# A change to a kernel

A Trainium2 kernel in raw Bass. Each change is traced through the code before it is run; then its result is given, and at the end why.

## The inputs

From the reference program:

~~~python
kernel_name = 'mk_gnn_preln_d4_gnn_r16_704b61'
~~~

The reference program's inputs, by name, type and shape:

~~~text
x: float32 [512, 512]
src: int32 [16384]
dst: int32 [16384]
edge_type_2: int32 [16384]
edge_weight: float32 [16384]
node_vec1: float32 [512, 1]
L0_gnn_W_gcn: float32 [2, 512, 512]
L0_gnn_b_gcn: float32 [2, 512]
L0_gnn_W_mlp: float32 [2, 512, 512]
L0_gnn_b_mlp: float32 [2, 512]
L1_gnn_f_w1: float32 [64, 16]
L1_gnn_f_b1: float32 [16]
L1_gnn_f_w2: float32 [16, 16]
L1_gnn_f_b2: float32 [16]
L1_gnn_s1_w: float32 [4, 16, 512]
L1_gnn_s1_b: float32 [4, 512]
L1_gnn_b1_w: float32 [4, 16, 512]
L1_gnn_b1_b: float32 [4, 512]
L1_gnn_wq: float32 [4, 512, 512]
L1_gnn_bq: float32 [4, 512]
L1_gnn_wk: float32 [4, 512, 512]
L1_gnn_bk: float32 [4, 512]
L1_gnn_wv: float32 [4, 512, 512]
L1_gnn_bv: float32 [4, 512]
L1_gnn_wo: float32 [4, 512, 512]
L1_gnn_bo: float32 [4, 512]
L1_gnn_s2_w: float32 [4, 16, 512]
L1_gnn_s2_b: float32 [4, 512]
L1_gnn_b2_w: float32 [4, 16, 512]
L1_gnn_b2_b: float32 [4, 512]
L1_gnn_m_w1: float32 [4, 512, 512]
L1_gnn_m_b1: float32 [4, 512]
L1_gnn_m_w2: float32 [4, 512, 512]
L1_gnn_m_b2: float32 [4, 512]
L2_gnn_W: float32 [512, 512]
L2_gnn_b: float32 [512]
L2_gnn_diffusion_weights: float32 [4]
L3_gnn_basis1: float32 [30, 512, 512]
L3_gnn_att1: float32 [2, 30]
L3_gnn_gate_w1: float32 [2, 512, 1]
L3_gnn_root1: float32 [512, 512]
L3_gnn_bias1: float32 [512]
L3_gnn_basis2: float32 [30, 512, 512]
L3_gnn_att2: float32 [2, 30]
L3_gnn_gate_w2: float32 [2, 512, 1]
L3_gnn_root2: float32 [512, 512]
L3_gnn_bias2: float32 [512]
~~~

## The kernel

This version passes the check below. Parts that the changes do not touch are left out, as marked.

~~~python
from contextlib import ExitStack
import concourse.bass as bass
from concourse import mybir
ALU = mybir.AluOpType
ACT = mybir.ActivationFunctionType
AX = mybir.AxisListType
F32 = mybir.dt.float32
F32R = mybir.dt.float32r
I32 = mybir.dt.int32
I16 = mybir.dt.int16
U8 = mybir.dt.uint8
P = 128
NODES = 512
D = 512
NT = NODES // P
KT = D // P
EDGES = 16384
ET = EDGES // P
BODY = 4
TURNS = ET // BODY
SLOTS = 2 * BODY
HALF = P // 2
HALVES = NODES // HALF
# ... lines 24 to 26 left out
BITS = TURNS.bit_length()
# ... lines 28 to 31 left out
EVICTS = 2
# ... lines 33 to 52 left out
QSLOTS = 3
WINDOW = GROUPS - 1 + STRIP
STEPS = 3
RING = 7
EPS = 1e-5
SCALE = DH ** -0.5
# ... lines 59 to 61 left out
class Tiles:
    def __init__(self, names, base, banks=None):
        self.at = {n: j for j, n in enumerate(names)}
        self.base, self.n, self.banks = base, len(names), banks
        self.end = base + len(names)
    def bank(self, name):
        return self.banks[name] if self.banks else self.at[name] % RING
def l1_order():
    ln = lambda s, t: [("S" + s, t), ("B" + s, t)]
# ... lines 71 to 84 left out
def program(nc, x_d, src_d, dst_d, type_d, w_d, noise_d, l0, l1, l2, l3, out_d, mix_d, ct_d, x_s):
    top = ExitStack()
    with top:
        def sb(name, shape, dt=F32, ctx=top):
            return ctx.enter_context(nc.sbuf_tensor(name, shape, dt))
# ... lines 90 to 100 stand in the diff
        PER = n1.n
        n2 = Tiles([("T", t) for t in range(4)] + [("A", k, t) for k in range(STEPS + 1) for t in range(4)],
                   n1.base + BLOCKS * PER)
        n3 = Tiles([("T", t) for t in range(4)]
                   + [n for l in range(2) for n in [("g", l)] + [("Z", l, r, t) for r in range(2) for t in range(4)]
                      + [("R", l, t) for t in range(4)]], n2.end)
        def highs(names, base):
            return {n: base + j for j, n in enumerate(names)}, base + len(names)
        hi0, e = highs([n for n in n0.at if n[0] in ("T", "V", "Y", "G", "U") or n[:2] == ("H", 0)], 0)
        HI1 = e
        names1 = [n for n in order1 if n[0] in ("Ta", "v", "q", "k", "PT", "PV", "Tb", "M")]
        hi1 = {n: j for j, n in enumerate(names1)}
        PERH = len(names1)
        hi2, e = highs([n for n in n2.at if n[0] == "T" or n[1] < STEPS], HI1 + BLOCKS * PERH)
# ... lines 115 to 120 stand in the diff
        sel = sb("sel", [P, 7, P], F32R)
        stk = sb("stk", [P, NODES], F32R)
        bias_rows = sb("bias_rows", [P, D], F32R)
        rowno = sb("rowno", [P, 1], I32)
# ... lines 125 to 127 left out
        half = sb("half", [P, NT])
        hasedge = sb("hasedge", [P, NT])
        rinv = sb("rinv", [P, NT])
        stats = sb("stats", [P, NT, 6])
        mv = sb("mv", [P, NT, 2])
        ve = sb("ve", [P, NT])
        rstd = sb("rstd", [P, NT])
        pace = sb("pace", [P, 64])
        nmean = sb("nmean", [P, NT])
# ... lines 137 to 153 left out
        wh = [sb(f"wh{s}", [P, KT, D], F32R) for s in range(3)]
# ... lines 155 to 157 left out
        wl = [sb(f"wl{s}", [P, KT, D], F32R) for s in range(3)]
# ... lines 159 to 165 left out
        Araw = sb("Araw", [P, NT, NODES], ctx=unsplit)
# ... lines 167 to 181 left out
        ohd = sb("ohd", [P, SLOTS, 2, P], F32R, ctx=ec2)
# ... lines 183 to 213 left out
        fb1 = sb("fb1", [COND, 1], ctx=ec2)
        fw2 = sb("fw2", [COND, P], ctx=ec2)
        cb = sb("cb", [P, 1], ctx=ec2)
        sil = [sb(f"sil{i}", [COND, NODES], ctx=ec2) for i in range(2)]
        ec2.close()
# ... lines 219 to 227 stand in the diff
        D2 = sb("D2", [P, NODES], ctx=roots)
        diag = sb("diag", [P, NT, P], ctx=roots)
        roots.close()
        hv = sb("hv", [P, 2, D], ctx=ec)
        slope = sb("slope", [P, 2, D], ctx=ec)
# ... lines 233 to 235 left out
        ec.close()
        c1 = ExitStack()
# ... lines 238 to 275 left out
        ring = top.enter_context(nc.psum_tensor("ring", [P, RING, 512], F32))
# ... lines 277 to 282 left out
        x_loaded = sem("x_loaded")
# ... lines 284 to 287 left out
        tile_ready = sem("tile_ready")
        tile_taken = sem("tile_taken")
# ... lines 290 to 293 left out
        ones_ready = sem("ones_ready")
        flags_ready = sem("flags_ready")
        dst_ready = sem("dst_ready")
        src_ready = sem("src_ready")
        vals_ready = sem("vals_ready")
# ... lines 299 to 304 stand in the diff
        ct_stored = sem("ct_stored")
        ct_loaded = sem("ct_loaded")
        att_loaded = sem("att_loaded")
        att_step = sem("att_step")
# ... lines 309 to 315 left out
        deg_step = sem("deg_step")
# ... lines 317 to 324 left out
        weight_hi = sem("weight_hi")
        weight_lo = sem("weight_lo")
        ln_stats = sem("ln_stats")
        ln_mv = sem("ln_mv")
# ... lines 329 to 334 stand in the diff
        xl_ready = sem("xl_ready")
        cond_clear = sem("cond_clear")
        cond_loaded = sem("cond_loaded")
        cond_hi = sem("cond_hi")
# ... lines 339 to 359 left out
        slot = lambda w: (w + 2) % 3
# ... lines 361 to 391 left out
        def pass_quad(k):
            held = mask if k == QSLOTS else quad[:, k, :, :]
            return held[0:QUADS * BASES, :, :]
        @block.sync
        def _(sp):
# ... lines 397 to 420 left out
            vecs = [l0["b_mlp"][0:1], l0["b_gcn"][1:2], l0["b_mlp"][1:2]]
# ... lines 422 to 432 left out
            def load_cond(b, n, ready):
                if ready is not None:
                    sp.wait_ge(cond_ready, ready)
                for k in range(2):
                    w_, b_ = l1[("s", "b")[k] + f"{n + 1}_w"], l1[("s", "b")[k] + f"{n + 1}_b"]
                    for g in range(3):
                        sp.dma_start(craw[32 * g:32 * g + COND, k, :],
                                     w_[bass.ds(b, 1)].rearrange("a c d -> (a c) d")).then_inc(cond_loaded, 16)
                    sp.dma_start(craw[96:98, k, :], b_[bass.ds(b, 1)].broadcast_to([2, D])).then_inc(cond_loaded, 16)
# ... lines 442 to 466 left out
            for g in range(GROUPS, EARLY_SETS * GROUPS):
                if g < PASS_GROUPS:
# ... lines 469 to 471 left out
                    elif g in (8, 10, 12):
                        w = (g - 8) // 2
                        sp.dma_start(wraw[slot(w)][:], weight_source(w)).then_inc(weight_loaded[slot(w)], 16)
# ... lines 475 to 486 left out
            sp.wait_ge(tile_taken, n0.end)
            sp.dma_start(rows(x_s), x[:]).then_inc(x_stored, 16)
            def block_loads(i, nxt, last):
# ... lines 490 to 502 left out
                if last:
                    sp.wait_ge(tile_taken, n1.base + i * PER + n1.at[("PT", HEADS - 1, NT - 1)] + 1)
                    sp.dma_start(x[:], rows(x_s)).then_inc(x_loaded, 16)
# ... lines 506 to 514 left out
            sp.wait_ge(tile_taken, n2.base)
# ... lines 516 to 523 left out
            for t in range(NT):
                sp.wait_ge(tile_taken, n3.base + n3.at[("R", 1, t)] + 1)
# ... lines 526 to 528 left out
        def _(pool):
# ... lines 530 to 586 left out
            def low_weight(w, s):
                pool.wait_ge(weight_hi, w + 1)
                for k in range(KT):
                    last = g.tensor_tensor(wl[s][:, k, :], wraw[s][:, k, :], wh[s][:, k, :].bitcast(F32), ALU.subtract)
                last.then_inc(weight_lo, 1)
            def inverse_root(n, t):
# ... lines 593 to 605 stand in the diff
                pool.wait_ge(adj_step, 2 * j + 1)
                d = both[:, j, j * P:(j + 1) * P]
                g.tensor_tensor(d, d, ident[:], ALU.add).then_inc(adj_step, 1)
            for w in range(3, W1 + 1):
                low_weight(w, slot(w))
            for t in range(NT):
                inverse_root(NT + 2 * t, t)
                inverse_root(NT + 2 * t + 1, t)
            def block_lows(i):
                for j in (1, 2, 3, 4):
                    low_weight(i * 6 + (W1 + j), j % 3)
                for t in range(NT):
                    inverse_root(i * 8 + (12 + t), t)
                for j in (5, 6):
                    low_weight(i * 6 + (W1 + j), j % 3)
                for t in range(NT):
                    inverse_root(i * 8 + (16 + t), t)
            with pool.Fori(0, BLOCKS) as i:
                block_lows(i)
            for t in range(NT):
                inverse_root(44 + t, t)
            for w in (W3, W3 + 1):
                low_weight(w, slot(w))
# ... lines 629 to 633 left out
        def _(act):
            a = nc.scalar
            def load_weight(s, source, freed=None):
                if freed is not None:
                    act.wait_ge(tile_ready, freed)
                act.dma_start(wraw[s][:], source).then_inc(weight_loaded[s], 16)
            def high_weight(s, turn_w):
                act.wait_ge(weight_loaded[s], turn_w * 16 + 16)
                a.activation(wh[s][:], wraw[s][:], ACT.Copy).then_inc(weight_hi, 1)
# ... lines 643 to 647 left out
            def hw(w):
                high_weight(slot(w), w // 3)
# ... lines 650 to 653 left out
            def bank(T, name):
                return ring[:, T.bank(name), :]
            def high(T, base, name, out, func=ACT.Copy, **kw):
                act.wait_ge(tile_ready, base + (T.at[name] + 1))
                src = bank(T, name)
                if len(out.shape) == 3:
                    src = src.rearrange("p (a b) -> p a b", a=out.shape[1])
                a.activation(out, src, func, **kw).then_inc(hi_ready, 1)
            act.drain().then_inc(set_taken, 1)
            act.drain().then_inc(set_stored, STORED)
            act.drain().then_inc(half_act, EVICTS)
# ... lines 665 to 667 left out
            a.activation(ones_r[:], ones[:], ACT.Copy).then_inc(ones_ready, 1)
            act.wait_ge(dst_loaded, 16)
            act.wait_ge(edges_loaded, 48)
            a.activation(efl[:], eint[:], ACT.Copy).then_inc(edges_cast, 1)
            act.wait_ge(tile_ready, pre.base + pre.at["tab"] + 1)
            a.activation(vals[:, :, 1].bitcast(F32R), ring[:, pre.bank("tab"), 3 * P:4 * P], ACT.Copy).then_inc(whi_ready, 1)
# ... lines 674 to 679 stand in the diff
            def same_source(s, n, count):
                act.wait_ge(distance_ready, n + 1)
                a.activation(ohs[:, s, :], ohs[:, s, :].bitcast(F32), ACT.Relu, bias=1.0, scale=-1.0).then_inc(src_ready, count)
            def source_tiles(s, n, turn):
                counts = [ACT_OF[0] + 1] + [b - a for a, b in zip(ACT_OF, ACT_OF[1:])]
                at = lambda u: bass.ds(turn * BODY + u, 1)
                distance(s + ACT_OF[0], n + ACT_OF[0], at(ACT_OF[0]), counts[0])
                for k, u in enumerate(ACT_OF):
                    if k + 1 < len(ACT_OF):
                        distance(s + ACT_OF[k + 1], n + ACT_OF[k + 1], at(ACT_OF[k + 1]), counts[k + 1])
                    same_source(s + u, n + u, counts[k])
            def evict(m, r):
                c = slice(r * HALF, (r + 1) * HALF)
                a.activation(Araw[c, m, :], ring[HALF:P, 2 * r:2 * r + 1, :], ACT.Copy).then_inc(half_act, 1)
                a.activation(CT[1][c, m, :], ring[0:HALF, 2 * r + 1:2 * r + 2, :], ACT.Copy).then_inc(half_act, 1)
            def unit(i, j, word):
# ... lines 696 to 710 stand in the diff
                word = word_of(k)
                for j in range(WORD):
                    with act.If(count > k * WORD + j):
                        unit(k * WORD + j, j, word)
            with act.Fori(0, NT) as m:
                for g in range(2):
                    word = word_of(m * 2 + g)
# ... lines 718 to 723 stand in the diff
                    later_units(k, count)
            with act.If(count > NEXT):
# ... lines 726 to 740 stand in the diff
            for m in range(KT):
                high(n0, n0.base, ("V", m), hb_h[1][:, m, :])
            lw(3)
            act.wait_ge(tile_taken, n0.base + n0.at["z1"] + 1)
            a.activation(sil[0][:], sil[1][:], ACT.Exp, scale=-1.0).then_inc(emb_act, 1)
            for m in range(NT):
                act.wait_ge(deg_step, 7 + m)
                a.activation(An_h[:, m, :], Araw[:, m, :], ACT.Copy).then_inc(deg_act, 1)
            take_set(NT)
            for t in range(NT):
                high(n0, n0.base, ("Y", t), hb_h[0][:, t, :])
# ... lines 752 to 755 left out
            def leak(l, t):
                act.wait_ge(tile_ready, n0.base + n0.at[("H", l, t)] + 1)
                if t >= 2 or l:
                    act.wait_ge(leaky_ready, 4 * l + t - 1)
                a.activation(slope[:, t % 2, :], bank(n0, ("H", l, t)), ACT.Copy, scale=0.01).then_inc(slope_ready, 1)
            for t in range(NT):
                leak(0, t)
                act.wait_ge(leaky_ready, t + 1)
                a.activation(hb_h[1][:, t, :], hv[:, t % 2, :], ACT.Copy).then_inc(hi_ready, 1)
# ... lines 765 to 780 left out
            def block_highs(i, last):
# ... lines 782 to 791 left out
                def exps(h):
                    pr = probs_of[h % 2]
                    for j in range(NT):
                        act.wait_ge(tile_taken, after(("s", h, j)))
# ... lines 796 to 813 left out
                def scale_probs(h):
                    act.wait_ge(rden_ready, i * (2 * HEADS) + (2 * h + 2))
                    pr = probs_of[h % 2]
                    for j in range(NT):
                        a.activation(pr[:, j, :], pr[:, j, :], ACT.Copy, scale=rden[:, h % 2, j:j + 1]).then_inc(probs_ready, 1)
# ... lines 819 to 888 left out
            for l in range(2):
# ... lines 890 to 892 left out
                for r in range(2):
                    for t in range(NT):
                        high(n3, n3.base, ("Z", l, r, t), Z_h[:, r, t, :], ACT.Identity,
                             scale=gate[:, 2 * t + r:2 * t + r + 1])
# ... lines 897 to 907 left out
        def _(dve):
# ... lines 909 to 911 left out
            def bank(T, name):
                return ring[:, T.bank(name), :]
            def ready(T, base, name):
                dve.wait_ge(tile_ready, base + (T.at[name] + 1))
            def taken(T, base, name):
                dve.wait_ge(tile_taken, base + (T.at[name] + 1))
# ... lines 918 to 930 left out
            def norm_stats(src, t, n):
                v.bn_stats(stats[:, t, :], src).then_inc(ln_stats, 1)
                dve.wait_ge(ln_stats, n + 1)
                hold()
                v.bn_aggr(mv[:, t, :], stats[:, t, :]).then_inc(ln_mv, 1)
                dve.wait_ge(ln_mv, n + 1)
                v.tensor_scalar(ve[:, t:t + 1], mv[:, t, 1:2], EPS, None, ALU.add).then_inc(ln_var, 1)
            def normalise(out, src, t, n):
                dve.wait_ge(ln_rstd, n + 1)
                v.tensor_scalar(out, src, mv[:, t, 0:1], rstd[:, t:t + 1], ALU.subtract, ALU.mult).then_inc(ln_xn, 1)
            dve.drain().then_inc(half_dve, EVICTS)
# ... lines 942 to 965 left out
            v.tensor_tensor(turn_hit[:], tile_hit[:].unsqueeze(2).broadcast_to([P, HALVES, TURNS]),
                            turn_of[:, 2, :].unsqueeze(1).broadcast_to([P, HALVES, TURNS]), ALU.mult).then_inc(table_ready, 1)
            v.tensor_copy(half_hit[:], tile_hit[:].unsqueeze(2).broadcast_to([P, HALVES, TURNS])).then_inc(table_ready, 1)
# ... lines 969 to 975 left out
            v.tensor_tensor(vals[:, :, 3], tab[:, 3 * P:4 * P], vals[:, :, 1], ALU.subtract).then_inc(tile_taken, 1)
# ... lines 977 to 981 left out
            v.scalar_tensor_tensor(unit_hit[:, 1:3], hits[:, 0:4:2], 1.0, unit_none[:], ALU.min, ALU.max).then_inc(tile_taken, 1)
# ... lines 983 to 985 left out
            v.scalar_tensor_tensor(unit_first[:], rank[:, 2:4], 1.0, first_code[:], ALU.is_equal, ALU.mult).then_inc(tile_taken, 1)
            dve.wait_ge(unit_step, 4)
            for c in range(2):
                v.tensor_scalar(unit_at[:, c, :], iota[:, 0:UNITS], unit_rank[:, c:c + 1], f(unit_hit[:, c + 1:c + 2]), ALU.is_equal, ALU.mult)
                if c == 0:
                    taken(pre, pre.base, "rank")
                    v.tensor_scalar(unit_code[:], unit_first[:], turn_f[:], None, ALU.add).then_inc(unit_step, 1)
            dve.wait_ge(unit_step, 5)
            v.tensor_tensor(unit_codes[:], unit_code[:].unsqueeze(2).broadcast_to([P, 2, WORD]),
                            unit_scale[:].unsqueeze(1).broadcast_to([P, 2, WORD]), ALU.mult).then_inc(unit_step, 1)
            ready(pre, pre.base, "words")
            v.tensor_copy(words[:], bank(pre, "words")[0:1, 0:WORDS + 1]).then_inc(tile_taken, 1)
            dve.wait_ge(tile_taken, pre.end)
            dve.drain().then_inc(flags_ready, 1)
            def selectors():
                v.tensor_scalar(selv[:, 1, :, :], selv[:, 0, :, :], 0.0, None, ALU.is_ge).then_inc(sel_step, 1)
                dve.wait_ge(sel_step, 1)
                v.scalar_tensor_tensor(sel[:].rearrange("p a b -> p (a b)"), selv[:, 0, :, :].rearrange("p a b -> p (a b)"), 1.0,
                                       selv[:, 1, :, :].rearrange("p a b -> p (a b)"), ALU.is_le, ALU.mult).then_inc(sel_step, 1)
                v.tensor_scalar(rowno[:], rowno[:], 1, None, ALU.bitwise_and).then_inc(sel_step, 1)
                dve.wait_ge(sel_step, 3)
                v.tensor_scalar(minus_odd[:], rowno[:], -1.0, None, ALU.mult).then_inc(sel_step, 1)
                ready(n0, n0.base, "vecs")
                gates = bank(n0, "vecs")[:, 0:4 * KT].rearrange("p (l r k) -> p l k r", l=2, r=2)
                bias = bank(n0, "vecs")[:, 4 * KT:5 * KT].unsqueeze(2).broadcast_to([P, KT, 2])
                v.tensor_copy(gwh[:], gates).then_inc(sel_step, 1)
                v.tensor_copy(bgh[:], bias).then_inc(sel_step, 1)
                dve.wait_ge(sel_step, 6)
                v.tensor_tensor(gwl[:], gates, f(gwh[:]), ALU.subtract).then_inc(sel_step, 1)
                v.tensor_tensor(bgl[:], bias, f(bgh[:]), ALU.subtract).then_inc(tile_taken, 1)
                taken(n0, n0.base, "vecs")
                dve.drain().then_inc(sel_step, 1)
            def bias_of_rows():
                ready(n0, n0.base, "c0")
                v.tensor_tensor(bias_raw[0:2, :], bias_raw[0:2, :], bank(n0, "c0")[0:2, :], ALU.add).then_inc(tile_taken, 1)
# ... lines 1021 to 1023 left out
                v.scalar_tensor_tensor(bias_rows[:], f(bias_rows[:]), minus_odd[:], bias_raw[:], ALU.mult, ALU.add).then_inc(sel_step, 1)
            def angles():
                dve.wait_ge(const_ready, 3)
                dve.wait_ge(small_loaded, 16 * SMALL)
                v.tensor_scalar(noise[:], noise[:], freq[:], 1.0 / PERIOD, ALU.mult, ALU.mult).then_inc(emb_step, 1)
                dve.wait_ge(emb_step, 1)
                v.tensor_scalar(noise[:], noise[:], quarter[:], None, ALU.add).then_inc(emb_step, 1)
                dve.wait_ge(emb_step, 2)
                v.tensor_scalar(rnd[:], noise[:], MAGIC, MAGIC, ALU.add, ALU.subtract).then_inc(emb_step, 1)
                dve.wait_ge(emb_step, 3)
                v.tensor_tensor(noise[:], noise[:], rnd[:], ALU.subtract).then_inc(emb_step, 1)
            def silu_argument():
                ready(n0, n0.base, "z1")
                v.tensor_scalar(sil[1][:], bank(n0, "z1")[0:COND, :], fb1[:], None, ALU.add).then_inc(tile_taken, 1)
            def silu():
                dve.wait_ge(emb_act, 2)
                v.tensor_scalar(sil[0][:], sil[0][:], 1.0, None, ALU.add).then_inc(emb_step, 1)
# ... lines 1041 to 1043 left out
                v.tensor_tensor(sil[0][:], sil[0][:], sil[1][:], ALU.mult).then_inc(emb_step, 1)
            def stack_conditioning():
                xn_c = selv[:, 0, 0:NT, :].rearrange("p a b -> p (a b)")
                ready(n0, n0.base, "z2")
                v.tensor_scalar(xn_c, bank(n0, "z2"), cb[:], None, ALU.add).then_inc(tile_taken, 1)
                taken(n0, n0.base, "z2")
                v.tensor_copy(stk[:], xn_c).then_inc(emb_step, 1)
                dve.wait_ge(emb_step, 8)
                v.scalar_tensor_tensor(stk[:], f(stk[:]), minus_low[:], xn_c, ALU.mult, ALU.add).then_inc(emb_step, 1)
            def split_cond(n, count):
                dve.wait_ge(cond_loaded, count * 128 + 128)
                v.tensor_copy(cond[:, 2 * n:2 * n + 2, :], craw[:]).then_inc(cond_hi, 1)
                dve.wait_ge(cond_hi, count + 1)
                v.scalar_tensor_tensor(cond[:, 2 * n:2 * n + 2, :], f(cond[:, 2 * n:2 * n + 2, :]), minus_loww[:], craw[:],
# ... lines 1058 to 1063 stand in the diff
                return v.scalar_tensor_tensor(out, at.unsqueeze(1).broadcast_to([P, 4, HALF]), dstT[:, e],
                                              vals[:, e, :].rearrange("p a b -> p (a b)").unsqueeze(2).broadcast_to([P, 4, HALF]),
                                              ALU.is_equal, ALU.mult)
            def evict(m, r, done):
                c = slice(r * HALF, (r + 1) * HALF)
                v.tensor_copy(Csum[c, m, :], ring[0:HALF, 2 * r:2 * r + 1, :]).then_inc(half_dve, 1)
                dve.wait_ge(half_act, done * EVICTS + 1)
                v.tensor_tensor(Araw[c, m, :], ring[HALF:P, 2 * r + 1:2 * r + 2, :], Araw[c, m, :], ALU.add).then_inc(half_dve, 1)
# ... lines 1072 to 1077 stand in the diff
                    s = j % 2 * BODY + u
                    e = bass.ds(turn * BODY + u, 1)
                    dve.wait_ge(onehot_used, i * BODY + (u + 1))
                    ins = destination(half, s, e)
# ... lines 1082 to 1094 stand in the diff
                word = word_of(k)
                for j in range(WORD):
                    with dve.If(count > k * WORD + j):
                        unit(k * WORD + j, j, word)
            dve.wait_ge(flags_ready, 1)
            dve.wait_ge(vals_ready, 1)
            with dve.Fori(0, SURE // WORD) as k:
# ... lines 1102 to 1107 stand in the diff
                    later_units(k, count)
            with dve.If(count > NEXT):
# ... lines 1110 to 1147 stand in the diff
            for m in range(NT):
                dve.wait_ge(deg_act, m + 1)
                v.tensor_tensor(An_l[:, m, :], Araw[:, m, :], f(An_h[:, m, :]), ALU.subtract).then_inc(deg_step, 1)
            for t in range(2):
                low_of(("Y", t), hb_l[0][:, t, :], hb_h[0][:, t, :])
            silu()
            for t in range(2, NT):
                low_of(("Y", t), hb_l[0][:, t, :], hb_h[0][:, t, :])
            stack_conditioning()
            def counts(j):
                ready(n0, n0.base, ("C", j))
                C = bank(n0, ("C", j))
                v.tensor_scalar(mask[:, j, :], C, 0.0, NOEDGE, ALU.is_equal, ALU.mult).then_inc(cnt_step, 1)
                v.tensor_scalar(ln_c[:, j, :], C, 1.0, None, ALU.max).then_inc(cnt_step, 1)
                v.reduce_max(rowsum[:, 1, j:j + 1], C, AX.X).then_inc(row_tops, 1)
                v.tensor_tensor(both[:, j, :], C, Csum[:, j, :], ALU.add).then_inc(tile_taken, 1)
            def block_input(t):
                normalise(xl[:, t, :], x[:, t, :], t, NT + 2 * t)
                dve.wait_ge(ln_xn, NT + t + 1)
                v.tensor_scalar(xl[:, t, :], xl[:, t, :], 0.0, None, ALU.max).then_inc(xl_ready, 1)
                dve.wait_ge(xl_ready, t + 1)
                norm_stats(xl[:, t, :], t, NT + 2 * t + 1)
            def leaky(l, t):
                dve.wait_ge(slope_ready, 4 * l + t + 1)
                v.tensor_tensor(hv[:, t % 2, :], bank(n0, ("H", l, t)), slope[:, t % 2, :], ALU.max).then_inc(leaky_ready, 1)
                dve.wait_ge(leaky_ready, 4 * l + t + 1)
            for t in range(NT):
                leaky(0, t)
                dve.wait_ge(hi_ready, hi0[("H", 0, t)] + 1)
                v.tensor_tensor(hb_l[1][:, t, :], hv[:, t % 2, :], f(hb_h[1][:, t, :]), ALU.subtract).then_inc(tile_taken, 1)
# ... lines 1178 to 1190 left out
            for t in range(NT):
                leaky(1, t)
                v.tensor_tensor(x[:, t, :], x[:, t, :], hv[:, t % 2, :], ALU.add).then_inc(tile_taken, 1)
# ... lines 1194 to 1207 left out
            for k in range(STEPS):
                v.tensor_scalar(rdw[:, k, :], rinv[:], dw[:, k + 1:k + 2], None, ALU.mult).then_inc(l2_step, 1)
            with dve.Fori(0, BLOCKS) as i:
# ... lines 1211 to 1217 left out
                def conditioned(s, t):
                    n = i * 8 + (8 + 4 * "ab".index(s) + t)
                    dve.wait_ge(ln_mv, n + 1)
                    ready(n1, b, ("S" + s, t))
                    v.scalar_tensor_tensor(yp[:, t, :], xl[:, t, :], mv[:, t, 0:1], bank(n1, ("S" + s, t)), ALU.subtract,
                                           ALU.mult).then_inc(tile_taken, 1)
                    dve.wait_ge(ln_rstd, n + 1)
                    taken(n1, b, ("S" + s, t))
                    ready(n1, b, ("B" + s, t))
                    v.scalar_tensor_tensor(yp[:, t, :], yp[:, t, :], rstd[:, t:t + 1], bank(n1, ("B" + s, t)), ALU.mult,
                                           ALU.add).then_inc(tile_taken, 1)
# ... lines 1229 to 1233 left out
                def residual(name, t):
                    ready(n1, b, (name, t))
                    v.tensor_tensor(xl[:, t, :], xl[:, t, :], bank(n1, (name, t)), ALU.add).then_inc(tile_taken, 1)
                def masked(h):
                    if h == 1:
                        dve.wait_ge(x_stored, 16)
                    for j in range(NT):
                        ready(n1, b, ("s", h, j))
                        hold()
                        v.tensor_tensor_reduce(out=probs_of[h % 2][:, j, :], in0=bank(n1, ("s", h, j)), in1=mask[:, j, :],
                                               scale=-SCALE, scalar=3e38, op0=ALU.add, op1=ALU.min,
                                               accum_out=nmin[:, h % 2, j:j + 1]).then_inc(tile_taken, 1)
                def inverse_sums(h):
# ... lines 1247 to 1250 left out
                    v.tensor_tensor(rden[:, h % 2, :], rden[:, h % 2, :], hasedge[:], ALU.mult).then_inc(rden_ready, 1)
# ... lines 1252 to 1387 left out
        def _(pe):
            te = nc.tensor
            def begin(T, base, name):
                j = T.at[name]
                if j >= RING or not isinstance(base, int):
                    pe.wait_ge(tile_taken, base + (j - RING + 1))
                elif j == 0:
                    pe.wait_ge(tile_taken, base)
                return ring[:, T.bank(name), :]
            def taken(T, base, name):
                pe.wait_ge(tile_taken, base + (T.at[name] + 1))
            def multiply(out, pairs):
                for n, (l, r) in enumerate(pairs):
                    last = te.matmul(out, l, r, start=n == 0, stop=n == len(pairs) - 1)
                return last
            def three(lh, ll, rh, rl):
                return [(lh, rh), (lh, rl), (ll, rh)]
            def cols(ap, k, m):
                return ap[:, k, m * P:(m + 1) * P]
# ... lines 1407 to 1426 left out
            def mix_groups(count):
                for t, k in early[:count]:
                    mix_group(t, k)
                del early[:count]
# ... lines 1431 to 1433 left out
            transposes(ring[:, pre.bank("tab"), :], [efl[:, 0, :], efl[:, 1, :], efl[:, 2, :], ewt[:]]).then_inc(tile_ready, 1)
# ... lines 1435 to 1445 left out
            last.then_inc(tile_ready, 1)
# ... lines 1447 to 1450 left out
            te.matmul(out[:, 2:4], upto_half[:], unit_hit[:, 1:3], start=True, stop=True).then_inc(tile_ready, 1)
# ... lines 1452 to 1458 left out
            last.then_inc(tile_ready, 1)
            zeros = zero_l[:].unsqueeze(1).broadcast_to([P, NODES // P, P])
            pe.drain().then_inc(onehot_used, SLOTS)
            half_no = pe.alloc_register("half_no")
# ... lines 1463 to 1465 left out
            def unit(i, j, word):
                first = pe.snap((word >> (BITS * j + BITS - 1)) & 1)
                with pe.If(first > 0):
                    done = pe.snap(half_no, min_val=0, max_val=HALVES - 1)
# ... lines 1470 to 1472 left out
                    pe.wait_ge(half_act, done * EVICTS + EVICTS)
                    zero(old[1], False).then_inc(half_ready, 1)
                    pe.wait_ge(half_dve, done * EVICTS + EVICTS)
# ... lines 1476 to 1478 left out
                half = pe.snap(half_no, min_val=0, max_val=HALVES - 1)
                banks = [bass.ds(pe.snap((half & 1) * 2 + b), 1) for b in range(2)]
# ... lines 1481 to 1516 left out
            with pe.If(count > SURE):
                with pe.Fori(SURE // WORD, NEXT // WORD) as k:
                    later_units(k, count)
            with pe.If(count > NEXT):
                with pe.Fori(NEXT // WORD, WORDS) as k:
                    with pe.If(count > k * WORD):
                        later_units(k, count)
            for b in range(2):
# ... lines 1525 to 1537 stand in the diff
            def counts(j):
                transposes(begin(n0, B, ("C", j)), [cols(Csum, m, j) for m in range(NT)]).then_inc(tile_ready, 1)
            def products(lh, ll, m, rh, rl):
                return [p for k in range(KT) for p in three(cols(lh, k, m), cols(ll, k, m), rh[:, k, :], rl[:, k, :])]
            for t in range(NT):
                pe.wait_ge(h0_hi, t + 1)
# ... lines 1544 to 1560 stand in the diff
            s = slot(1)
            pe.wait_ge(weight_lo, 2)
            pe.wait_ge(sel_step, 8)
            multiply(begin(n0, B, "c0")[0:2, :], [p for k in range(KT) for p in three(bgh[:, k, :], bgl[:, k, :], wh[s][:, k, :], wl[s][:, k, :])]
                     ).then_inc(tile_ready, 1)
            mix_groups(1)
            taken(n0, B, ("V", KT - 1))
            for t in range(NT):
                tile0(("Y", t), products(hb_h[1], hb_l[1], t, wh[s], wl[s]))
            pe.wait_ge(emb_step, 7)
            te.matmul(begin(n0, B, "z2"), fw2[:], sil[0][:], start=True, stop=True).then_inc(tile_ready, 1)
            mix_groups(1)
            pe.wait_ge(deg_step, 2 + 3 * NT)
            pe.wait_ge(sel_step, 10)
            taken(n0, B, ("Y", NT - 1))
            for t in range(NT):
                tile0(("H", 0, t), [bias_to_rows(0, bias_rows)] + products(An_h, An_l, t, hb_h[0], hb_l[0]))
            mix_groups(1)
            taken(n0, B, ("H", 0, NT - 1))
            for m in range(KT):
                tile0(("G", m), products(hb_h[1], hb_l[1], m, An_h, An_l))
            mix_groups(1)
# ... lines 1583 to 1596 left out
                tile0(("H", 1, t), [bias_to_rows(3, bias_rows)] + products(hb_h[1], hb_l[1], t, wh[s], wl[s]))
            assert not early
            pe.wait_ge(tile_taken, n1.base)
            pe.wait_ge(emb_step, 9)
            def attention_block(i):
# ... lines 1602 to 1605 left out
                def done(name):
                    taken(n1, b, name)
                def tile(name, pairs):
                    multiply(begin(n1, b, name), pairs).then_inc(tile_ready, 1)
# ... lines 1610 to 1613 left out
                    tile(("S" + s, t), [(stk[:, t * P:(t + 1) * P], cond[:, 2 * n, :])])
                    tile(("B" + s, t), [(stk[:, t * P:(t + 1) * P], cond[:, 2 * n + 1, :])])
                def transpose_rows(s, t):
                    done(("B" + s, t))
                    out = begin(n1, b, ("T" + s, t))
                    transposes(out, [cols(yp, t, k) for k in range(KT)]).then_inc(tile_ready, 1)
# ... lines 1620 to 1629 left out
                def value(t, w):
                    done(("Ta", t))
                    out = begin(n1, b, ("v", t))
                    part(out, [p for k in range(KT) for p in three(cols(yT_h, k, t), cols(yT_l, k, t), w[0][:, k, :], w[1][:, k, :])],
                         first=True)
                    if t == 0:
                        pe.wait_ge(brow_ready, i + 1)
                    part(out, [bias_to_rows(0, brow)], last=True).then_inc(tile_ready, 1)
# ... lines 1638 to 1646 left out
                def probs_T(h):
                    for m in range(NT):
# ... lines 1649 to 1651 left out
                        transposes(out, [cols(probs_of[h % 2], j, m) for j in range(NT)]).then_inc(tile_ready, 1)
                def mean_value(h):
# ... lines 1654 to 1656 left out
                    for m in range(NT):
                        done(("PT", h, m))
                        last = part(out, three(cols(vm_h, m, h), cols(vm_l, m, h), PT_h[:, m, :], PT_l[:, m, :]),
                                    first=m == 0, last=m == NT - 1)
                    last.then_inc(tile_ready, 1)
                def hidden(m, half, w):
# ... lines 1663 to 1667 left out
                    if half:
                        ins.then_inc(tile_ready, 1)
# ... lines 1670 to 1753 left out
            B = n2.base
# ... lines 1755 to 1758 left out
                transposes(begin(n2, B, ("T", t)), [cols(y2, t, k) for k in range(KT)]).then_inc(tile_ready, 1)
# ... lines 1760 to 1776 left out
            B = n3.base
            for t in range(NT):
                pe.wait_ge(y_ready, NT + t + 1)
                transposes(begin(n3, B, ("T", t)), [cols(y3, t, k) for k in range(KT)]).then_inc(tile_ready, 1)
# ... lines 1781 to 1810 left out
                    multiply(begin(n3, B, ("R", l, m)), pairs).then_inc(tile_ready, 1)
# ... lines 1812 to 1841 left out
~~~

## The check

Each version is built for the chip and then run in the instruction-level simulator with its race detector on. The run must end, and the outputs must be finite and agree with the reference within bounds. A version can fail by a data race, a semaphore race, a deadlock, NaN or inf, wrong values, a read of memory that it has not written, or a refusal by the build. The simulator fills memory that was never written with NaN and refuses most reads of bytes that still belong to an earlier tile.

## Change 1, to the kernel above

~~~diff
--- before.py
+++ after.py
@@ -90,11 +90,11 @@
         def sem(name):
             return top.enter_context(nc.semaphore(name))
         pre = Tiles(["tab", "flag", "rank", "words"], 0, {"tab": 4, "flag": 5, "rank": 6, "words": 5})
-        mid = Tiles(["deg"], pre.end)
-        n0 = Tiles([("T", t) for t in range(4)] + ["vecs", ("V", 0), ("V", 1), "dinv", ("V", 2), ("V", 3), "z1", "c0"]
+        n0 = Tiles([("T", t) for t in range(4)] + ["vecs", "deg"] + [("V", m) for m in range(4)] + ["dinv", "z1", "c0"]
                    + [("Y", t) for t in range(4)] + ["z2"] + [("H", 0, t) for t in range(4)] + [("G", t) for t in range(4)]
                    + [("C", 0), ("C", 1), ("U", 0), ("C", 2), ("U", 1), ("C", 3), ("U", 2), ("U", 3)]
-                   + [("H", 1, t) for t in range(4)], mid.end)
+                   + [("H", 1, t) for t in range(4)], pre.end)
+        n0.banks = {n: (j + 4) % RING for n, j in n0.at.items()}
         order1 = l1_order()
         n1 = Tiles(order1, n0.end)
         assert n1.n % RING == 0
@@ -115,6 +115,7 @@
         hi3, e = highs([n for n in n3.at if n[0] in ("T", "Z") or (n[0] == "R" and n[1] == 0)], e)
         x = sb("x", [P, NT, D])
         mask = sb("mask", [P, NT, NODES])
+        xn0 = mask
         adj = sb("adj", [P, NT, NODES], U8)
         ident = sb("ident", [P, P])
         ones = sb("ones", [P, P])
@@ -219,9 +220,6 @@
         An_h = sb("An_h", [P, NT, NODES], F32R, ctx=ec)
         hb_h = [sb(f"hb_h{i}", [P, NT, D], F32R, ctx=ec) for i in range(2)]
         hb_l = [sb("hb_l0", [P, NT, D], F32R, ctx=ec)]
-        first = ExitStack()
-        xn0 = sb("xn0", [P, NT, D], ctx=first)
-        first.close()
         hb_l.append(sb("hb_l1", [P, NT, D], F32R, ctx=ec))
         dg = sb("dg", [P, 4, NT], ctx=ec)
         roots = ExitStack()
@@ -299,6 +297,7 @@
         distance_ready = sem("distance_ready")
         onehot_used = sem("onehot_used")
         half_ready = sem("half_ready")
+        marks_made = sem("marks_made")
         half_act = sem("half_act")
         half_dve = sem("half_dve")
         ct_ready = sem("ct_ready")
@@ -329,6 +328,7 @@
         ln_var = sem("ln_var")
         ln_rstd = sem("ln_rstd")
         ln_xn = sem("ln_xn")
+        mean_step = sem("mean_step")
         h0_hi = sem("h0_hi")
         slope_ready = sem("slope_ready")
         leaky_ready = sem("leaky_ready")
@@ -593,13 +593,18 @@
                 pool.wait_ge(ln_var, n + 1)
                 g.tensor_tensor(rstd[:, t:t + 1], ve[:, t:t + 1], half[:, 0:1], ALU.pow).then_inc(ln_rstd, 1)
             pool.wait_ge(const_ready, 3)
-            for t in range(NT):
-                inverse_root(t, t)
+            pool.wait_ge(ln_var, NT)
+            g.tensor_tensor(rstd[:], ve[:], half[:], ALU.pow).then_inc(ln_rstd, NT)
+            pool.wait_ge(ln_rstd, NT)
+            g.tensor_tensor(nmean[:], mv[:, :, 0], rstd[:], ALU.mult).then_inc(mean_step, 1)
+            pool.wait_ge(mean_step, 1)
+            g.tensor_scalar(nmean[:], nmean[:], -1.0, None, ALU.mult).then_inc(ln_xn, NT)
+            pool.wait_ge(marks_made, 1)
             low_weight(0, slot(0))
+            low_weight(1, slot(1))
             pool.wait_ge(deg_step, 1)
             g.tensor_tensor(dg[:, 2, :], dg[:, 1, :], half[:], ALU.pow).then_inc(deg_pool, 1)
-            for w in (1, 2):
-                low_weight(w, slot(w))
+            low_weight(2, slot(2))
             for j in range(NT):
                 pool.wait_ge(tile_taken, n0.base + n0.at[("C", j)] + 1)
                 g.tensor_scalar(both[:, j, :], both[:, j, :], 1.0, None, ALU.min).then_inc(adj_step, 1)
@@ -674,6 +679,8 @@
             act.wait_ge(flags_ready, 1)
             half_no = act.alloc_register("half_no")
             act.reg_mov(half_no, 0)
+            held = act.alloc_register("held")
+            act.reg_mov(held, 0)
             def distance(s, n, e, count):
                 act.wait_ge(onehot_used, n + 1)
                 a.activation(ohs[:, s, :], iota[:], ACT.Abs, bias=minus_srcT[:, e]).then_inc(distance_ready, count)
@@ -696,15 +703,16 @@
                 turn = act.snap((word >> (BITS * j)) & (TURNS - 1))
                 first = act.snap((word >> (BITS * j + BITS - 1)) & 1)
                 source_tiles(j % 2 * BODY, i * BODY, turn)
-                act.reg_add(half_no, half_no, first)
-                with act.If(first > 0):
-                    done = act.snap(half_no, min_val=0, max_val=HALVES - 1)
+                done = act.snap(half_no, min_val=0, max_val=HALVES - 1)
+                with act.If(act.snap(held, min_val=0, max_val=1) > 0):
                     act.wait_ge(half_ready, done)
                     m = bass.ds(((done + HALVES - 1) >> 1) & (NT - 1), 1)
                     with act.If((done & 1) > 0):
                         evict(m, 0)
                     with act.Else():
                         evict(m, 1)
+                act.reg_add(half_no, half_no, first)
+                act.reg_mov(held, first)
             def word_of(k):
                 return act.value_load(words[0:1, bass.ds(k, 1)])
             def later_units(k, count):
@@ -718,6 +726,7 @@
                     for j in range(WORD):
                         unit(m * (2 * WORD) + (g * WORD + j), j, word)
                 take_set(m)
+            hw(0)
             count = act.value_load(words[0:1, WORDS:WORDS + 1])
             with act.If(count > SURE):
                 with act.Fori(SURE // WORD, NEXT // WORD) as k:
@@ -726,15 +735,17 @@
                 with act.Fori(NEXT // WORD, WORDS) as k:
                     with act.If(count > k * WORD):
                         later_units(k, count)
+            act.wait_ge(ln_xn, NT)
+            for t in range(NT):
+                a.activation(xn0[:, t, :], x[:, t, :], ACT.Relu, bias=nmean[:, t:t + 1], scale=rstd[:, t:t + 1]).then_inc(h0_hi, 1)
+            with act.If(act.snap(held, min_val=0, max_val=1) > 0):
+                act.wait_ge(half_ready, HALVES - 1)
+                evict(slice(NT - 1, NT), 0)
             act.wait_ge(half_ready, HALVES)
             evict(slice(NT - 1, NT), 1)
-            hw(0)
+            for t in range(NT):
+                high(n0, n0.base, ("T", t), hb_h[0][:, :, t * P:(t + 1) * P])
             hw(1)
-            for t in range(NT):
-                act.wait_ge(ln_xn, t + 1)
-                a.activation(xn0[:, t, :], x[:, t, :], ACT.Relu, bias=nmean[:, t:t + 1], scale=rstd[:, t:t + 1]).then_inc(h0_hi, 1)
-            for t in range(NT):
-                high(n0, n0.base, ("T", t), hb_h[0][:, :, t * P:(t + 1) * P])
             act.wait_ge(emb_step, 4)
             a.activation(rnd[:], noise[:], ACT.Sin, scale=TURN).then_inc(emb_act, 1)
             hw(2)
@@ -1058,6 +1069,8 @@
                                        ALU.mult, ALU.add).then_inc(cond_ready, 1)
             half_no = dve.alloc_register("half_no")
             dve.reg_mov(half_no, 0)
+            held = dve.alloc_register("held")
+            dve.reg_mov(held, 0)
             def destination(half, s, e):
                 at = iota[:, bass.ds(half * HALF, HALF)]
                 out = ohd[:, s, :, :].rearrange("p a (b d) -> p (a b) d", b=2)
@@ -1072,6 +1085,7 @@
             def unit(i, j, word):
                 turn = dve.snap((word >> (BITS * j)) & (TURNS - 1))
                 first = dve.snap((word >> (BITS * j + BITS - 1)) & 1)
+                done = dve.snap(half_no, min_val=0, max_val=HALVES - 1)
                 dve.reg_add(half_no, half_no, first)
                 half = dve.snap(half_no, min_val=0, max_val=HALVES - 1)
                 for u in range(BODY):
@@ -1082,13 +1096,14 @@
                     if u not in ACT_OF:
                         ins = v.tensor_scalar(ohs[:, s, :], iota[:], srcT[:, e], None, ALU.is_equal)
                     ins.then_inc(dst_ready, 1)
-                with dve.If(first > 0):
-                    dve.wait_ge(half_ready, half)
-                    m = bass.ds(((half + HALVES - 1) >> 1) & (NT - 1), 1)
-                    with dve.If((half & 1) > 0):
-                        evict(m, 0, half)
+                with dve.If(dve.snap(held, min_val=0, max_val=1) > 0):
+                    dve.wait_ge(half_ready, done)
+                    m = bass.ds(((done + HALVES - 1) >> 1) & (NT - 1), 1)
+                    with dve.If((done & 1) > 0):
+                        evict(m, 0, done)
                     with dve.Else():
-                        evict(m, 1, half)
+                        evict(m, 1, done)
+                dve.reg_mov(held, first)
             def word_of(k):
                 return dve.value_load(words[0:1, bass.ds(k, 1)])
             def later_units(k, count):
@@ -1102,6 +1117,14 @@
                 word = word_of(k)
                 for j in range(WORD):
                     unit(k * WORD + j, j, word)
+            dve.wait_ge(x_loaded, 16)
+            for t in range(NT):
+                v.bn_stats(stats[:, t, :], x[:, t, :]).then_inc(ln_stats, 1)
+            for t in range(NT):
+                dve.wait_ge(ln_stats, t + 1)
+                v.bn_aggr(mv[:, t, :], stats[:, t, :]).then_inc(ln_mv, 1)
+            dve.wait_ge(ln_mv, NT)
+            v.tensor_scalar(ve[:], mv[:, :, 1], EPS, None, ALU.add).then_inc(ln_var, NT)
             count = dve.value_load(words[0:1, WORDS:WORDS + 1])
             with dve.If(count > SURE):
                 with dve.Fori(SURE // WORD, NEXT // WORD) as k:
@@ -1110,38 +1133,34 @@
                 with dve.Fori(NEXT // WORD, WORDS) as k:
                     with dve.If(count > k * WORD):
                         later_units(k, count)
+            dve.drain().then_inc(marks_made, 1)
+            with dve.If(dve.snap(held, min_val=0, max_val=1) > 0):
+                dve.wait_ge(half_ready, HALVES - 1)
+                evict(slice(NT - 1, NT), 0, HALVES - 1)
             dve.wait_ge(half_ready, HALVES)
             evict(slice(NT - 1, NT), 1, HALVES)
-            dve.wait_ge(x_loaded, 16)
-            for t in range(NT):
-                norm_stats(x[:, t, :], t, t)
-            for t in range(NT):
-                dve.wait_ge(ln_rstd, t + 1)
-                v.scalar_tensor_tensor(nmean[:, t:t + 1], mv[:, t, 0:1], -1.0, rstd[:, t:t + 1], ALU.mult, ALU.mult).then_inc(ln_xn, 1)
-            angles()
             def low_of(name, out, hi):
                 low(n0, n0.base, name, hi0[name], out, hi)
-            ready(mid, mid.base, "deg")
-            v.tensor_copy(dg[:, 0, :], bank(mid, "deg")[:, 0:2 * NT:2]).then_inc(tile_taken, 1)
-            taken(mid, mid.base, "deg")
-            v.tensor_scalar(dg[:, 1, :], dg[:, 0, :], 1e-37, None, ALU.max).then_inc(deg_step, 1)
             for t in range(NT):
                 c = slice(t * P, (t + 1) * P)
                 low_of(("T", t), hb_l[0][:, :, c], hb_h[0][:, :, c])
+            angles()
+            selectors()
+            ready(n0, n0.base, "deg")
+            v.tensor_copy(dg[:, 0, :], bank(n0, "deg")[:, 0:2 * NT:2]).then_inc(tile_taken, 1)
+            taken(n0, n0.base, "deg")
+            v.tensor_scalar(dg[:, 1, :], dg[:, 0, :], 1e-37, None, ALU.max).then_inc(deg_step, 1)
             dve.wait_ge(deg_pool, 1)
             v.scalar_tensor_tensor(dg[:, 3, :], dg[:, 0, :], 0.0, dg[:, 2, :], ALU.is_gt, ALU.mult).then_inc(deg_step, 1)
             dve.wait_ge(deg_step, 2)
             for j in range(NT):
                 v.tensor_scalar(diag[:, j, :], ident[:], dg[:, 3, j:j + 1], None, ALU.mult).then_inc(deg_step, 1)
-            selectors()
-            for m in range(2):
+            for m in range(KT):
                 low_of(("V", m), hb_l[1][:, m, :], hb_h[1][:, m, :])
             ready(n0, n0.base, "dinv")
             v.tensor_copy(D2[:], bank(n0, "dinv")).then_inc(tile_taken, 1)
             taken(n0, n0.base, "dinv")
             for m in range(NT):
-                if m >= 2:
-                    low_of(("V", m), hb_l[1][:, m, :], hb_h[1][:, m, :])
                 v.scalar_tensor_tensor(Araw[:, m, :], Araw[:, m, :], dg[:, 3, m:m + 1], D2[:], ALU.mult, ALU.mult).then_inc(deg_step, 1)
             silu_argument()
             bias_of_rows()
@@ -1525,13 +1544,8 @@
                 last = zero(2 + b, False)
             last.then_inc(half_ready, 1)
             mix_groups(1)
-            pe.wait_ge(half_act, EVICTS * (HALVES + 1))
-            pe.wait_ge(half_dve, EVICTS * (HALVES + 1))
-            out = begin(mid, mid.base, "deg")
-            for j in range(NT):
-                last = multiply(out[:, 2 * j:2 * j + 2], [(cols(Araw, m, j), ones[:, 0:2]) for m in range(NT)])
-            last.then_inc(tile_ready, 1)
-            mix_groups(1)
+            pe.wait_ge(half_act, EVICTS * HALVES)
+            pe.wait_ge(half_dve, EVICTS * HALVES)
             B = n0.base
             def tile0(name, pairs):
                 multiply(begin(n0, B, name), pairs).then_inc(tile_ready, 1)
@@ -1544,17 +1558,32 @@
                 transposes(begin(n0, B, ("T", t)), [cols(xn0, t, k) for k in range(KT)]).then_inc(tile_ready, 1)
             pe.wait_ge(small_loaded, 16 * SMALL)
             te.transpose(begin(n0, B, "vecs")[:, 0:VECS * KT], vec_rows[:], ident[0:VECS * KT, 0:VECS * KT]).then_inc(tile_ready, 1)
+            mix_groups(1)
+            s = slot(0)
+            pe.wait_ge(weight_hi, 1)
+            pe.wait_ge(half_act, EVICTS * (HALVES + 1))
+            pe.wait_ge(half_dve, EVICTS * (HALVES + 1))
+            taken(n0, B, ("T", NT - 1))
+            for m in range(KT):
+                out = begin(n0, B, ("V", m))
+                for k in range(KT):
+                    te.matmul(out, cols(wh[s], k, m), hb_h[0][:, k, :], start=k == 0, stop=False)
+                    te.matmul(out, cols(wh[s], k, m), hb_l[0][:, k, :], start=False, stop=False)
+            out = begin(n0, B, "deg")
+            for j in range(NT):
+                last = multiply(out[:, 2 * j:2 * j + 2], [(cols(Araw, m, j), ones[:, 0:2]) for m in range(NT)])
+            last.then_inc(tile_ready, 1)
             pe.wait_ge(weight_lo, 1)
-            taken(n0, B, ("T", NT - 1))
-            s = slot(0)
             for m in range(KT):
-                tile0(("V", m), products(wh[s], wl[s], m, hb_h[0], hb_l[0]))
-                if m == 1:
-                    pe.wait_ge(deg_step, 2 + NT)
-                    out = begin(n0, B, "dinv")
-                    for j in range(NT):
-                        last = te.matmul(out[:, j * P:(j + 1) * P], ones[:], diag[:, j, :], start=True, stop=True)
-                    last.then_inc(tile_ready, 1)
+                out = ring[:, n0.bank(("V", m)), :]
+                for k in range(KT):
+                    last = te.matmul(out, cols(wl[s], k, m), hb_h[0][:, k, :], start=False, stop=k == KT - 1)
+                last.then_inc(tile_ready, 1)
+            pe.wait_ge(deg_step, 2 + NT)
+            out = begin(n0, B, "dinv")
+            for j in range(NT):
+                last = te.matmul(out[:, j * P:(j + 1) * P], ones[:], diag[:, j, :], start=True, stop=True)
+            last.then_inc(tile_ready, 1)
             pe.wait_ge(emb_act, 1)
             te.matmul(begin(n0, B, "z1")[0:COND, :], fw1[:], rnd[:], start=True, stop=True).then_inc(tile_ready, 1)
             mix_groups(1)
~~~

### Trace

**1. The hunks.**
- Tile tables: `mid` goes, `deg` enters `n0` at index 5, the V tiles become contiguous, and `n0.banks` is `(j + 4) % 7`.
- SBUF: `xn0` becomes the same tensor as `mask`, and its own closed allocation goes.
- Semaphores: `marks_made` and `mean_step` are new.
- Pool: batched `rstd`, `nmean` in two ops, a `marks_made` wait, and `low_weight(1)` ahead of `deg_step`.
- ACT and DVE units: a `held` register defers each eviction by one unit, with a tail eviction added.
- ACT: `hw(0)` and the `xn0` activations move ahead of the last evictions.
- DVE: batched statistics move ahead of the optional units. `angles`, `selectors` and `deg` are reordered.
- PE: the T transposes run after 7 evicted halves. V is split around `deg`.

**2. Tile counts and banks.** Old: `mid` 1 and `n0` 37, from base 4, ending at 42. New: 4 + 1 + 1 + 4 + 3 = 13, plus 4, 1, 4, 4, 8 and 4 = 38, also ending at 42. Banks: T0..T3 = 4, 5, 6, 0; vecs 1; deg 2; V0..V3 = 3, 4, 5, 6; dinv 0; z1 1; c0 2. The last tile, j = 37, is in bank 6, and `n1` starts at 0 after `pe.wait_ge(tile_taken, n1.base)`. `begin` waits for tile j − 7, which is still the previous holder of the bank.

**3. First use of the ring by n0.** T0 waits for `tile_taken` 4, so all four `pre` tiles are out of banks 4, 5 and 6. Are banks 0 and 1 free for T3 and vecs? They hold half 6, since `(half & 1) * 2` is 0. `half_act` starts at 2 and gains 2 per half, so `EVICTS * HALVES` = 16 means halves 0..6 are out. `half_dve` is waited for likewise. Half 7 is in banks 2 and 3, and deg and V0 come after the waits for 18.

**4. Deferred eviction, by hand.** `half_no` starts at 0. Suppose unit i is the first transition. ACT builds sources, takes done = 0, finds held 0, then adds 1 and sets held to 1. Unit i+1 builds its sources, takes done = 1, waits for `half_ready` 1 and evicts m = ((1+7)>>1)&3 = 0 with r = 0, which is half 0. In the middle, done = 4 gives m = 5&3 = 1, r = 1, which is half 3. DVE takes `done` before its own `reg_add` and `half` after it, so its destination still uses the new half. Its wait for done = 1 is `half_act` 3, one above the initial 2.

If the final unit is a transition, held stays 1 with half_no = 7. The tail evicts `slice(3, 4)`, r = 0, which is half 6. Otherwise half 6 already left in the following unit.

**5. Can the deferral deadlock?** PE reads `done` for the old half and waits for `done*2 + 2`. For consecutive transitions at i and i+1, PE at i+1 needs half d evicted. ACT does that in unit i+1 after its sources. Those sources need `onehot_used` (i+1)·4+u+1, and with 8 initial credits that asks for PE to have consumed unit i−1 only. PE signals half d at unit i, before it handles unit i+1. There is no cycle. The bank being read is reopened only after that `half_act` and `half_dve` wait.

**6. Layer-norm batch.** `ln_stats`, `ln_mv`, `ln_var`, `ln_rstd` and `ln_xn` each end at 4, as before, so later waits such as `n + 1` with n = 4 keep their meaning. DVE waits between `bn_stats`, `bn_aggr` and `ve`. Pool waits for its own `ln_rstd` before reading `rstd`, and for `mean_step` before rewriting `nmean`. The Trainium skill's page on the GPSIMD engine says consecutive Pool instructions do not synchronise the cores across partitions; these reads stay in-partition and are waited for anyway. All operands are [P, 4] in SBUF, which Pool may touch. ACT's read of `x` follows `x_loaded` through DVE, Pool and `ln_xn`. The removed `norm_stats` calls contained `hold()`, whose body is left out.

**7. ACT's wait for `ln_xn`.** Could it block the last evictions? DVE issues the statistics before its optional units, and Pool needs only them and `const_ready`. DVE's own evictions may wait for ACT, but the statistics precede those that belong to optional units. Earlier ones are fed by ACT before its wait. PE's T transposes wait for `h0_hi` and then meet ACT's output. This closes.

**8. `xn0` on `mask`.** `mask` has the dtype and shape of the old `xn0`. Its `counts` writes wait for tile C, far after the T transposes, so the later side is ordered through PE. On the earlier side, `pass_quad` can return `mask` for `k == QSLOTS`. The loads and readers of that slot are left out. ACT writes `xn0` only after the four `take_set(m)` calls, and a pass slot would be done by then if `take_set` covers it. No printed line contradicts this.

**9. V around deg.** V0 to V3 each start once in separate banks, and deg opens groups only in bank 2. The TensorE writes in bank 2 clear no bits in banks 3 to 6. The wl products come later with `start=False` and finish each group with one `tile_ready`. The order of increments is T, vecs, deg, V, dinv, z1, matching the table. The DVE release order is the same: `low_of` T, `selectors`, deg, V, dinv, z1. PE reads `wh` after `weight_hi` 1, `hb_l` and `hb_h` after T3 is taken, `wl` after `weight_lo` 1, and Araw after 18.

**10. Cross-engine cycle in the new order.** Pool `low_weight(1)` needs `weight_hi` 2. ACT reaches `hw(1)` after the T highs, which need only PE. `deg_step` 1 needs PE's deg, which needs no Pool work beyond the statistics. PE's `weight_lo` 1 needs `marks_made`, given by DVE before its tail waits. dinv needs `deg_step` 6, which is 1 + 1 + 4. An_h waits for 7 + m, and 14 is still 2 + 3·4.

**11. `hw(0)` and wl moved early.** `wh` and `wl` are allocated on `top`. Whether their bytes were held by an earlier closed scope is in left-out lines, as is what precedes the SP load at g = 8. The old `hw(0)` also came before `take_set(NT)`, so that load cannot depend on it. `hb_h[0]` may share closed one-hot storage, but its first write waits for T's `tile_ready`, which follows every edge matmul on PE.

**12. mix_groups.** One call is removed after deg and one added after vecs, so `assert not early` keeps its count.

**13. Weighing.** No printed line yields a fault. The riskiest new access is ACT writing `mask` as `xn0` while a quad pass might still use it; only the order after `take_set(m)` stands for it, with its body unseen. The forecast is a pass, with a data race as the main alternative.

Verdict before the run: it passes the check (chance of passing: 72 in 100).

### Result

The version passed the check. It also gave the right result on a Trainium2 chip.

## Why change 1 passed

A near version failed with a data race:

~~~text
RaceCondition: Single-core race (core 0)
WRITE(xn0) without proper synchronization with prior op READ(ohd) which is PE instruction #417, but this WRITE is only synchronized with PE instructions through #411.
Prior Instruction I-7321 :  PE Matmult out=[dt.float32@ring_set:R[PE_tmp_7308][[3584, 128], [1, 512]]] in=[dt.float32r@ohs_set+3072:[[4096, 128], [1, 512]], dt.float32r@ohd_set+1664:[[2048, 128], [1, 128]]] start_tensor_calc=False stop_tensor_calc=False tile_size=(128, 128) tile_position=(0, 0)  update:S[onehot_used]++1
[cut]
~~~

From that version to this one:

~~~diff
--- before.py
+++ after.py
@@ -116,4 +116,5 @@
         x = sb("x", [P, NT, D])
         mask = sb("mask", [P, NT, NODES])
+        xn0 = mask
         adj = sb("adj", [P, NT, NODES], U8)
         ident = sb("ident", [P, P])
@@ -220,7 +221,4 @@
         hb_h = [sb(f"hb_h{i}", [P, NT, D], F32R, ctx=ec) for i in range(2)]
         hb_l = [sb("hb_l0", [P, NT, D], F32R, ctx=ec)]
-        first = ExitStack()
-        xn0 = sb("xn0", [P, NT, D], ctx=first)
-        first.close()
         hb_l.append(sb("hb_l1", [P, NT, D], F32R, ctx=ec))
         dg = sb("dg", [P, 4, NT], ctx=ec)
~~~

The easiest place to break it is the early ACT write of `xn0`. In the kernel before the change, the `xn0` activations stood after `act.wait_ge(half_ready, HALVES)`. PE raises that count only after the edge matmuls, so the one-hot tiles were finished. The change moves the activations ahead of that wait and leaves `act.wait_ge(ln_xn, NT)`, which orders DVE statistics and Pool arithmetic but not PE's last edge matmuls.

The near version kept `xn0 = sb("xn0", [P, NT, D], ctx=first)`, allocated after `ec2.close()`, while `ohd` belonged to `ec2`. Its message names WRITE(xn0) against READ(ohd) by PE #417, with ACT synchronized only through #411, so the two share bytes. `xn0 = mask` moves the write to a tensor of the `top` scope, away from `ohd`. The message shows that the first write into reused bytes needs an ordering after the earlier tensor's last readers; it says nothing of the later side.

`hb_h[0]` is also allocated after `ec2.close()`, but its first write in `high` waits for the T tiles' `tile_ready`, which PE posts after the edge matmuls. On the later side, `mask[:, j, :]` is written only after `ready(n0, n0.base, ("C", j))`, long after the T transposes. The earlier use of `mask` as a pass slot is ordered in left-out lines, likely through `take_set`.

The trace in hindsight. The forecast was right. Steps 7 and 8 carried it: the early write was found free of deadlock, and `mask` safe on its later side. The real danger was only half reached. Step 1 noted that the closed allocation goes, and step 11 suspected closed one-hot storage under `hb_h[0]`, but no step said that the old `xn0` place would race with `ohd` once the `half_ready` wait no longer came first. Recounted: `n0` has 38 tiles ending at 42, 16 covers halves 0 to 6, and `deg_step` reaches 6, 10 and 14. Step 8 rested on the unseen body of `take_set`, and step 11 on unseen loads and scopes; the passing run found no fault there on the tested input. Step 6 left the dropped `hold()` open; the simulator and chip runs showed no harm from it.

To carry over. When a write into a buffer that reuses a closed scope's bytes is moved ahead of a wait, check whether that wait was what ordered it after the earlier tensor's last readers, and if so whether the buffer now lives on other bytes.
